# A change to a kernel

A Trainium2 kernel in raw Bass. Each change is traced through the code before it is run; then its result is given, and at the end why.

## The inputs

From the reference program:

~~~python
kernel_name = 'mk_pixart_seq_d4_seqx_r8_919e9a'
~~~

The reference program's inputs, by name, type and shape:

~~~text
x: float32 [8, 256, 128]
cond_1024: float32 [8, 128]
ctx_768: float32 [8, 1601, 96]
L0_xcond_ln1_w: float32 [128]
L0_xcond_ln1_b: float32 [128]
L0_xcond_g1_w: float32 [128, 128]
L0_xcond_g1_b: float32 [128]
L0_xcond_b1_w: float32 [128, 128]
L0_xcond_b1_b: float32 [128]
L0_xcond_ln2_w: float32 [128]
L0_xcond_ln2_b: float32 [128]
L0_xcond_g2_w: float32 [128, 128]
L0_xcond_g2_b: float32 [128]
L0_xcond_b2_w: float32 [128, 128]
L0_xcond_b2_b: float32 [128]
L0_xcond_sa_wq: float32 [128, 1024]
L0_xcond_sa_wkv: float32 [128, 2048]
L0_xcond_sa_wo: float32 [1024, 128]
L0_xcond_sa_bo: float32 [128]
L0_xcond_ca_lnc_w: float32 [96]
L0_xcond_ca_lnc_b: float32 [96]
L0_xcond_ca_wq: float32 [128, 1024]
L0_xcond_ca_wkv: float32 [96, 2048]
L0_xcond_ca_wo: float32 [1024, 128]
L0_xcond_ca_bo: float32 [128]
L0_xcond_ff_w1: float32 [128, 512]
L0_xcond_ff_b1: float32 [512]
L0_xcond_ff_w2: float32 [512, 128]
L0_xcond_ff_b2: float32 [128]
L1_xcond_W_ada: float32 [128, 768]
L1_xcond_b_ada: float32 [768]
L1_xcond_W_qkv: float32 [128, 384]
L1_xcond_b_qkv: float32 [384]
L1_xcond_W_proj: float32 [128, 128]
L1_xcond_b_proj: float32 [128]
L1_xcond_W_ctx: float32 [96, 128]
L1_xcond_b_ctx: float32 [128]
L1_xcond_W_q: float32 [128, 128]
L1_xcond_W_k: float32 [128, 128]
L1_xcond_W_v: float32 [128, 128]
L1_xcond_W_out: float32 [128, 128]
L1_xcond_b_out: float32 [128]
L1_xcond_W_fc1: float32 [128, 512]
L1_xcond_b_fc1: float32 [512]
L1_xcond_W_fc2: float32 [512, 128]
L1_xcond_b_fc2: float32 [128]
L2_xcond_n1_w: float32 [128, 256]
L2_xcond_n1_b: float32 [256]
L2_xcond_n2_w: float32 [128, 256]
L2_xcond_n2_b: float32 [256]
L2_xcond_n3_w: float32 [128, 256]
L2_xcond_n3_b: float32 [256]
L2_xcond_q1: float32 [128, 1024]
L2_xcond_k1: float32 [128, 1024]
L2_xcond_v1: float32 [128, 1024]
L2_xcond_o1_w: float32 [1024, 128]
L2_xcond_o1_b: float32 [128]
L2_xcond_q2: float32 [128, 1024]
L2_xcond_k2: float32 [96, 1024]
L2_xcond_v2: float32 [96, 1024]
L2_xcond_o2_w: float32 [1024, 128]
L2_xcond_o2_b: float32 [128]
L2_xcond_ff_w1: float32 [128, 1024]
L2_xcond_ff_b1: float32 [1024]
L2_xcond_ff_w2: float32 [512, 128]
L2_xcond_ff_b2: float32 [128]
L3_xcond_adaln_w: float32 [1152, 128]
L3_xcond_adaln_b: float32 [1152]
L3_xcond_qn_w: float32 [8]
L3_xcond_qn_b: float32 [8]
L3_xcond_kn_w: float32 [8]
L3_xcond_kn_b: float32 [8]
L3_xcond_ca_in_w: float32 [384, 128]
L3_xcond_ca_in_b: float32 [384]
L3_xcond_ca_out_w: float32 [128, 128]
L3_xcond_ca_out_b: float32 [128]
L3_xcond_cond_w: float32 [128, 96]
L3_xcond_cond_b: float32 [128]
L3_xcond_w1: float32 [512, 128]
L3_xcond_w3: float32 [512, 128]
L3_xcond_w2: float32 [128, 512]
~~~

## The kernel

This version passes the check below. Parts that the changes do not touch are left out, as marked.

~~~python
from contextlib import ExitStack
from dataclasses import dataclass
import concourse.bass as bass
from concourse import mybir
F32 = mybir.dt.float32
BF16 = mybir.dt.bfloat16
F16 = mybir.dt.float16
ALU = mybir.AluOpType
ACT = mybir.ActivationFunctionType
AX = mybir.AxisListType
P = 128
B, N, D = 8, 256, 128
M, DC = 1601, 96
H = 16
QT = N // P
CT = -(-M // P)
LAST = M - (CT - 1) * P
MP = CT * P
FF = 4
# ... lines 20 to 26 stand in the diff
        self.sub, self.wide, self.cross, self.rope, self.src, self.time = sub, wide, cross, rope, src, time
        self.heads = 2 if wide else 4
        self.units = H // self.heads
        self.keys = M if cross else N
        self.kt = -(-self.keys // P)
        self.pairs = -(-self.kt // 2)
        self.halves = 1 if wide else 2
        self.chunks = self.kt * self.halves
# ... lines 35 to 52 left out
    def wide_jobs(self):
# ... lines 54 to 57 left out
        if not self.cross:
            return op(0) + op(1) + [("low", 0, 0), ("low", 1, 0), ("max", (0, None), 0), ("max", (1, None), 0),
# ... lines 60 to 62 left out
        out = op(0) + op(1) + [("low", 0, 0)] + op(2) + [("low", 1, 0)]
        out += op(3) + [("low", 2, 0)] + maxima(0) + op(4) + [("low", 3, 0)] + maxima(1)
        out += vals[0:1] + [("low", 4, 0)] + maxima(2) + vals[1:2] + maxima(3)
# ... lines 66 to 71 left out
    def rows(self, t):
        return min(P, self.keys - t * P)
    def tiles(self, pair):
        return range(2 * pair, min(2 * pair + 2, self.kt))
    def chunks_of(self, pair):
# ... lines 77 to 83 stand in the diff
ATT = {**WIDE, **NARROW}
FFN = {2: 0, 5: 1, 8: 2, 11: 3}
END = 12
NARROW_AT = {s: i for i, s in enumerate(NARROW)}
ATTS = [ATT[s] for s in sorted(ATT)]
BEFORE = {s: ATTS[i - 1] for i, s in enumerate([*sorted(ATT), END]) if i}
def prelude(s):
# ... lines 91 to 93 left out
    t, before = ATT.get(s), BEFORE[s]
    if not before.wide:
        out += [("turn", s, q) for q in range(QT)] + [("back", s, 0)]
    out.append(("project", s, 0))
# ... lines 98 to 119 left out
    return kind not in QUIET
# ... lines 121 to 129 left out
def make_units():
    out, chunk, wide_at, narrow_at = [], 0, 0, 0
    for b in range(B // 2):
        for t in ATTS:
            for u in (2 * b, 2 * b + 1):
                for p in range(t.units):
                    out.append(Unit(len(out), t, u, p, chunk, wide_at, narrow_at))
                    chunk += t.chunks
                    wide_at += t.wide
                    narrow_at += not t.wide
    return out
UNITS = make_units()
LAST_UNIT = {(un.t.sub, un.u): un for un in UNITS if un.p == un.t.units - 1}
def sequence():
    out = []
    for b in range(B // 2):
        for t in ATTS:
            for u in (2 * b, 2 * b + 1):
                if t.sub == 0 and b:
                    out.append((END, u - 2))
                out.append((t.sub, u))
    return out + [(END, B - 2), (END, B - 1)]
PRELUDES = sequence()
ROPE_OPS = [(un.n, i) for un in UNITS if un.t.rope for i in range(un.t.ops)]
ROPE_AT = {one: r for r, one in enumerate(ROPE_OPS)}
CHUNKS = [(un, c) for un in UNITS for c in range(un.t.chunks)]
# ... lines 156 to 161 stand in the diff
    begins, ends, expanded, values_at, scores_at, scored, done = {}, {}, {}, {}, {}, {}, {}
    free = -500.0
    def put(time, *what):
        out.append((time, len(out), what))
    def place_prelude(s, u, begin):
        nonlocal free
        at = free
# ... lines 169 to 208 left out
    def place_jobs(un):
# ... lines 210 to 241 left out
        elif t.wide:
            for j, kind in enumerate(kinds):
                units, more = LEAD.get(kind, (0, 0.0))
                times[j] = first + units * t.time + more + 0.01 * j
        else:
            for j, kind in enumerate(kinds):
                times[j] = first - (0.3 if kind == "shift" else t.time - 0.2 - 0.01 * j)
        done["due", n] = times[t.shift_job]
        for j, kind in enumerate(kinds):
            if kind == "sum":
                last = un.p == t.units - 1
                at = values_at[n, t.pairs - 1] + (2.0 if last else 3.5 if t.cross else t.time + 0.6)
                put(at, "job", n, j)
                put(at + (1.5 if last else 3.0), "scale", n)
# ... lines 256 to 258 left out
                at = min(at, first - 0.0001 * (len(kinds) - j))
                at = max(at, floor + 0.0001 * j) if floor + 0.0001 * len(kinds) < first else at
            if kind == "val":
                if n >= 2:
# ... lines 263 to 269 stand in the diff
    for un in UNITS:
        t, n = un.t, un.n
        if un.p == 0:
            if t.sub == 0 and un.u >= 2:
# ... lines 274 to 278 left out
        for pair in range(t.pairs):
            values_at[n, pair] = clock + (pair + 0.6) * t.time / t.pairs
            put(values_at[n, pair], "values", n, pair)
        put(values_at[n, t.pairs - 1] + 0.0005, "close", n)
        clock += t.time
# ... lines 284 to 293 left out
def op_job(t, i):
    return t.jobs.index(("op", i, 0))
def holds(one):
    if one[0] == "pre":
        kind, sub, j = prelude(one[1])[one[3]]
        on_act = kind in ("ctx", "fold", "val", "back") or kind == "ff" and (FFN[sub] < 2 or j % 2 == 0)
# ... lines 300 to 306 stand in the diff
    return what[0] == "values" or what[0] == "job" and UNITS[what[1]].t.jobs[what[2]][0] == "sum"
class Plan:
    def __init__(self, static):
        self.parts, self.streams, self.begun = {}, {}, {}
        self.wide = [un for un in UNITS if un.t.wide]
        self.narrow = [un for un in UNITS if not un.t.wide]
        for time, i, one in static:
            place = {"pre": self.pre, "job": self.job, "scores": self.scores, "values": self.values,
                     "close": self.close, "scale": self.scale, "copy": self.copy, "expand": self.expand,
                     "mask": self.mask}[one[0]]
            place((time, i), one)
    def part(self, engine, stream, due, what, dur, deps, lat=0.1):
        self.parts[engine, what] = (dur, lat, deps)
        self.streams.setdefault(engine, {}).setdefault(stream, []).append((due, what))
    def chunk_parts(self, g):
        un, c = CHUNKS[g]
# ... lines 323 to 327 left out
    def pre(self, due, one):
        _, s, u, m = one
        kind, sub, j = prelude(s)[m]
        t, before = ATT.get(s), BEFORE.get(s)
# ... lines 332 to 367 left out
        elif kind in ("keys", "queries"):
# ... lines 369 to 419 left out
        elif kind == "ffout":
# ... lines 421 to 424 left out
            if u % 2 or s == END:
                on("SP", 1.4, pe, *([dve] if s == END else []), lat=4.0)
# ... lines 427 to 429 left out
        un, j = UNITS[one[1]], one[2]
        t, n = un.t, un.n
        kind, i, k = t.jobs[j]
# ... lines 433 to 439 left out
    def wide_job(self, due, one, un, t, n, j, kind, i, k, pe):
        at = un.wide_at
        w = N if i == 0 or not isinstance(i, int) else t.kc[i - 1][1]
        if kind == "op":
# ... lines 444 to 465 stand in the diff
            self.part("DVE", "low", due, one, 0.1 + w * 0.0028, [("ACT", ("job", n, op_job(t, i)))])
        elif kind == "max":
            deps = [("DVE", ("job", n, t.jobs.index(("low", k + 1, 0)))), ("DVE", ("job", n, t.jobs.index(("low", 0, 0))))]
            self.part("PE", "max", due, one, 0.21 if t.cross else 0.3, deps, 0.2)
# ... lines 470 to 478 left out
        elif kind == "val":
            back = 2 if t.cross else VS_SLOTS
# ... lines 481 to 502 left out
        old = self.narrow[un.narrow_at - 1] if un.narrow_at else None
# ... lines 504 to 508 left out
    def scores(self, due, one):
        g = one[1]
        un, c = CHUNKS[g]
        t, n = un.t, un.n
        deps = []
# ... lines 514 to 520 left out
        deps = [("PE", one)]
# ... lines 522 to 526 left out
        un = UNITS[n]
        t = un.t
        deps = [("ACT", ("scores", un.chunk + c)) for c in t.chunks_of(pair)]
# ... lines 530 to 539 left out
        self.part("PE", "values", due, one, 0.43 * tiles, deps, 0.25)
# ... lines 541 to 548 left out
        un = UNITS[n]
        deps = [("PE", ("values", n, un.t.pairs - 1))]
# ... lines 551 to 556 left out
        un = UNITS[one[1]]
        self.part("POOL", "scale", due, one, 0.75, [("DVE", ("job", un.n, un.t.sum_job)), ("ACT", ("close", un.n))])
    def copy(self, due, one):
        un = UNITS[one[1]]
        self.part("SP", "copy", due, one, 1.4, [("ACT", ("job", un.n, un.t.last_op))], 2.2)
    def expand(self, due, one):
        un = UNITS[one[1]]
        deps = []
# ... lines 565 to 572 left out
        un = UNITS[one[1]]
        deps = [("SP", ("expand", un.n))]
# ... lines 575 to 594 left out
                    if e == "PE" and in_tiles(what) != tiled:
# ... lines 596 to 675 left out
ROPE_COLS = max(w for t in ATTS if t.rope for _, w in t.kc)
X_COLS = max(X_WIDE, X_NARROW, N_MOD * P)
class Count:
    def __init__(self, sem, steps, credit=0):
        self.sem, self.credit, self.base, self.total = sem, credit, {}, 0
# ... lines 681 to 683 left out
    def at(self, key, c=0):
        return self.base[key] + c + self.credit
def build(nc, a):
    with ExitStack() as ctx:
        def sb(name, shape, dt=F32):
            return ctx.enter_context(nc.sbuf_tensor(name, shape, dt))
# ... lines 690 to 700 left out
        rope_cos = sb("rope_cos", [P, M])
# ... lines 702 to 734 left out
        region = sb("region", [P, X_COLS])
        kop_few = sb("kop_few", [P, 2, 2, N], F16)
        cop_few = sb("cop_few", [P, 2, 2, N], F16)
        x_cop = sb("x_cop", [P, 2, 2, MP], F16)
# ... lines 739 to 747 stand in the diff
        max_cols = sb("max_cols", [P, QT, 32], F16)
        ident_half = sb("ident_half", [P, P], F16)
        probs = sb("probs", [P, PROBS, BANK])
        o_inv = sb("o_inv", [P, 2, N])
# ... lines 752 to 755 left out
        nk = sb("nk", [P, NK_SLOTS, MP], F16)
        nq = sb("nq", [P, NK_SLOTS, N], F16)
        qm = sb("qm", [P, QM_SLOTS, 4, N], F16)
# ... lines 759 to 775 left out
        scores = psum("scores", [P, SLOTS, BANK])
        ring = psum("ring", [P, RING, BANK])
# ... lines 778 to 783 left out
        def per_unit(name, of, credit=0):
            return Count(sem(name), [(un.n, of(un)) for un in UNITS], credit)
        def per_prelude(name, of, credit=0):
            return Count(sem(name), [((s, u), of(s, u)) for s, u in PRELUDES], credit)
        def kinds_of(kind, n=1):
            return lambda s, u: n * sum(k == kind for k, _, _ in prelude(s))
# ... lines 790 to 799 stand in the diff
        c_in = [per_unit(f"c_in{z}", lambda un, z=z: 32 * (un.t.wide and un.n % 2 == z)) for z in range(2)]
        max_ready = per_unit("max_ready", lambda un: 1)
        cols_ready = per_unit("cols_ready", lambda un: 1)
        scores_full = per_unit("scores_full", lambda un: un.t.chunks)
        exp_done = per_unit("exp_done", lambda un: un.t.chunks)
        av_done = per_unit("av_done", lambda un: un.t.pairs)
        weight_step = per_unit("weight_step", lambda un: un.t.adds(un.t.pairs - 1) if un.t.wide else 0)
        wide_out = per_unit("wide_out", lambda un: int(un.t.wide))
        o_copied = per_unit("o_copied", lambda un: 1)
        stage_in = [per_unit(f"stage_in{z}", lambda un, z=z: 32 * (un.t.wide and un.wide_at % 2 == z))
                    for z in range(2)]
        v_in = [per_unit(f"v_in{z}", lambda un, z=z: 16 * (un.t.wide and un.wide_at % 2 == z)) for z in range(2)]
        wo_in = per_unit("wo_in", lambda un: 16 * (un.t.wide and un.p == 0))
        nk_in = [per_unit(f"nk_in{z}", lambda un, z=z: 48 * (not un.t.wide and un.narrow_at % NK_SLOTS == z))
                 for z in range(NK_SLOTS)]
        nq_in = [per_unit(f"nq_in{z}", lambda un, z=z: 48 * (not un.t.wide and un.narrow_at % NK_SLOTS == z))
                 for z in range(NK_SLOTS)]
        masked = per_unit("masked", lambda un: int(not un.t.wide))
# ... lines 818 to 847 left out
        waited_sp, waited_dve, waited_pe, waited_pool, waited_act = (
            sem(f"waited_{name}") for name in ("sp", "dve", "pe", "pool", "act"))
# ... lines 850 to 852 left out
        def bank(one):
            return RING_AT[one][1]
# ... lines 855 to 857 left out
        def release(one):
            return slot_free[bank(one)].sem, 1
        def taken(one):
            r = slot_free[bank(one)]
            return r.sem, r.at("all", RING_AT[one][2] + 1)
# ... lines 863 to 866 left out
        def item_of(s, u, kind, j=0):
# ... lines 868 to 875 left out
        def norms_before(s, m):
            return sum(kind == "stats" for kind, _, _ in prelude(s)[:m])
        def splits_before(s, m):
            return sum(kind in ("keys", "queries") for kind, _, _ in prelude(s)[:m])
# ... lines 880 to 883 left out
        def rope_width(n, i):
            return UNITS[n].t.kc[i - 1][1] if i else N
        def rope_value(count, r):
            n, i = ROPE_OPS[r]
# ... lines 888 to 899 stand in the diff
            return (x_cop if un.t.cross else cop_few)[:, un.n % 2, :, :]
        def values_of(un):
            if un.t.wide:
                return x_v[:, un.wide_at % 2, :, :] if un.t.cross else v_few[:, un.wide_at % VS_SLOTS, :, :]
# ... lines 904 to 924 left out
        def wide_before(un):
            return next(o for o in UNITS if o.t.wide and o.wide_at == un.wide_at - 1)
        @block.sync
        def _(sp):
            for dst, src in ((cols[:, :], a["cols"]), (rows[:, :], a["rows"][:, 0:R_USED]), (ident, a["squares"][:, 0:P]),
# ... lines 930 to 932 left out
                sp.dma_start(dst, src).then_inc(const_in, 16)
# ... lines 934 to 936 left out
            def load_tokens(b):
                for u in (2 * b, 2 * b + 1):
                    sp.dma_start(x_in[:, u % 2, :, :], tokens[u, :, :, :]).then_inc(x_in_done.sem, 16)
            def load_context(u):
                whole = (CT - 1) * P
                sp.dma_start(ctx_in[:, 0:CT - 1, :], context[u, 0:whole, :].rearrange("(t p) d -> p t d", p=P))\
                    .then_inc(ctx_in_done.sem, 16)
                sp.dma_start(ctx_in[0:LAST, CT - 1, :], context[u, whole:M, :]).then_inc(ctx_in_done.sem, 16)
            def load_weights(un):
                z, blob = un.wide_at % 2, a[f"wide{un.t.sub}"]
                to = stage[:, z, :]
                src = blob[un.p, :, 0:SQS]
                sp.dma_start(to[:, W_Q:W_Q + P].rearrange("p (h c) -> p h c", h=2),
# ... lines 950 to 960 stand in the diff
            def load_value_weights(un):
                z, blob = un.wide_at % 2, a[f"wide{un.t.sub}"]
                sp.dma_start(v_stage[:, z, :], blob[un.p, :, SV:SV + P]).then_inc(v_in[z].sem, 16)
            def load_output_weights(un):
                blob = a[f"wide{un.t.sub}"]
                w = SO if un.t.rope else SQS
                sp.dma_start(wo_stage[:, :, :], blob[:, :, w:w + P].rearrange("g p c -> p g c")).then_inc(wo_in.sem, 16)
            def load_hidden_weights(l):
                w = 512 if l < 2 else 1024
                sp.dma_start(ff1_w[:, 0:w // P, :].rearrange("p f d -> p (f d)"), a["ff1_w"][:, FF1_AT[l]:FF1_AT[l] + w])\
                    .then_inc(ff_in.sem, 16)
                sp.dma_start(ff2_w[:, :, :].rearrange("p f d -> p (f d)"), a["ff2_w"][:, l * FF * P:(l + 1) * FF * P])\
# ... lines 973 to 975 left out
            def wait(what):
                sp.wait_ge(*what)
                sp.sem_inc(waited_sp, 1)
            def program():
                for one in ORDER_OF["SP"]:
# ... lines 981 to 992 left out
                    elif one[0] == "copy":
# ... lines 994 to 996 left out
                        for h in range(2):
                            part = slice(64 * h, 64 * h + 64)
                            sp.dma_start(cop[part, h, 0:un.t.keys], kop[part, h, 0:un.t.keys]).then_inc(c_in[z].sem, 16)
                    elif one[0] == "expand":
                        un = UNITS[one[1]]
                        s, u, z = un.t.sub, un.u, un.narrow_at % NK_SLOTS
                        if un.narrow_at >= NK_SLOTS:
                            old = narrow_before(un, NK_SLOTS)
                            wait((scores_full.sem, scores_full.at(old.n, old.t.chunks)))
                        if un.p == 0:
                            wait(taken(item_of(s, u, "queries")))
                        k, q = split_of(s, u, "keys"), split_of(s, u, "queries")
                        part = slice(32 * un.p, 32 * un.p + 32)
                        for block_, of_k, of_q in ((1, 0, 0), (2, 1, 0), (3, 0, 1)):
                            to = slice(32 * block_, 32 * block_ + 32)
                            sp.dma_start(nq[to, z, :], q[part, of_q, :]).then_inc(nq_in[z].sem, 16)
                        for block_, of_k, of_q in ((1, 0, 0), (2, 1, 0), (3, 0, 1)):
                            to = slice(32 * block_, 32 * block_ + 32)
                            sp.dma_start(nk[to, z, 0:un.t.keys], k[part, of_k, 0:un.t.keys]).then_inc(nk_in[z].sem, 16)
                    elif one[0] == "pre":
# ... lines 1017 to 1033 left out
                        if kind == "ffout" and s == END:
                            wait((x_out_ready.sem, x_out_ready.at((END, u), 1)))
                            sp.dma_start(result[u, :, :, :], x_out[:, u % 2, :, :]).then_inc(x_out_sent[u % 2].sem, 16)
# ... lines 1037 to 1048 left out
            for n in range(4):
# ... lines 1050 to 1053 left out
                sp.dma_start(narrow_w[:, n, W_NV, :], spread[:, n, NV:NV + P]).then_inc(narrow_in, 16)
# ... lines 1055 to 1068 left out
        def _(pool):
# ... lines 1070 to 1089 left out
            def program():
                def pre(one):
# ... lines 1092 to 1100 left out
                    elif kind == "ctx" and j == 4:
                        pool.wait_ge(*full(("pre", s, u, m - 1)))
                        for k, (op, by) in enumerate(((ALU.subtract, ctx_mv[:, :, 0]), (ALU.mult, ctx_rstd[:, :]))):
                            if k:
                                pool.wait_ge(ctx_norm_ready.sem, ctx_norm_ready.at((s, u), 1))
                            else:
                                pool.sem_inc(waited_pool, 1)
# ... lines 1108 to 1113 left out
                    elif kind == "stats":
# ... lines 1115 to 1117 left out
                        pool.tensor_tensor(var[:, :], mv[:, :, 1], eps[:, 0:QT], ALU.add).then_inc(var_ready.sem, 1)
# ... lines 1119 to 1127 left out
                    elif kind == "val" and j == 0 and ATT[s].cross:
                        pool.wait_ge(*full(one))
                        pool.sem_inc(waited_pool, 1)
# ... lines 1131 to 1151 left out
                def divide(un):
                    pool.wait_ge(*taken(("job", un.n, un.t.sum_job)))
                    pool.wait_ge(o_copied.sem, o_copied.at(un.n, 1))
                    pool.tensor_tensor(attn[:, un.p, :], attn[:, un.p, :], o_inv[:, un.wide_at % 2, :], ALU.mult)\
                        .then_inc(wide_out.sem, 1)
                def mask_queries(un):
                    z = un.narrow_at % NK_SLOTS
                    pool.wait_ge(nq_in[z].sem, nq_in[z].at(un.n, 48))
                    if un.narrow_at >= QM_SLOTS:
                        old = narrow_before(un, QM_SLOTS)
                        pool.wait_ge(scores_full.sem, scores_full.at(old.n, old.t.chunks))
                    pool.tensor_tensor(qm[:, un.narrow_at % QM_SLOTS, :, :], nq[:, z, :].unsqueeze(1).broadcast_to([P, 4, N]),
                                       head_mask[:, :].unsqueeze(2).broadcast_to([P, 4, N]), ALU.mult)\
                        .then_inc(masked.sem, 1)
                def sines(n, i):
# ... lines 1167 to 1173 stand in the diff
                        pre(one)
                    elif one[0] == "sines":
                        sines(one[1], one[2])
                    elif one[0] == "mask":
# ... lines 1178 to 1184 left out
        def _(pe):
# ... lines 1186 to 1195 left out
            def program():
                def stored(s, u, m):
                    pe.wait_ge(*taken(("pre", s, u, m)))
                def pre(one):
# ... lines 1200 to 1232 left out
                    elif kind == "back":
                        for half in latest([("pre", s, u, m - QT + q) for q in range(QT)]):
                            pe.wait_ge(*taken(half))
# ... lines 1236 to 1318 left out
                def wide_job(one):
# ... lines 1320 to 1326 left out
                    if un.p == 0 and (j == 0 or kind == "val" and i == 0):
                        stored(t.sub, u, len(prelude(t.sub)) - 1)
                        if t.sub == 1:
                            for turned in latest([("pre", 1, u, m) for m in of_kind(1, "ctx")]):
                                pe.wait_ge(*taken(turned))
                    if j == 0:
                        pe.wait_ge(stage_in[w_at].sem, stage_in[w_at].at(n, 32))
                    if kind == "max":
                        if t.rope:
                            pe.wait_ge(low_done.sem, low_done.at(n, k + 2))
                        else:
                            pe.wait_ge(*taken(("job", n, op_job(t, k + 1))))
# ... lines 1339 to 1349 left out
                    elif kind == "op":
                        a0, w = t.kc[i - 1]
                        last = mm(out[:, 0:w], stage[0:t.dk, w_at, W_K:W_K + P], src[0:t.dk, a0:a0 + w], True, True)
                    elif kind == "max":
                        h, q = i
                        a0, w = t.kc[k]
# ... lines 1356 to 1371 left out
                def narrow_job(one):
# ... lines 1373 to 1375 left out
                    if j == 0:
                        pe.wait_ge(nk_in[z].sem, nk_in[z].at(n, 48))
                        pe.sem_inc(waited_pe, 1)
# ... lines 1379 to 1387 left out
                    else:
                        h, q = i
                        a0, w = t.kc[k]
# ... lines 1391 to 1394 left out
                def make_scores(g):
# ... lines 1396 to 1398 left out
                    if c == 0:
                        pe.wait_ge(*taken(("job", n, t.shift_job)))
                        if t.wide:
                            pe.wait_ge(c_in[z].sem, c_in[z].at(n, 32))
                            pe.sem_inc(waited_pe, 1)
# ... lines 1404 to 1416 left out
                    last.then_inc(scores_full.sem, 1)
                def weigh_values(n, pair):
                    un = UNITS[n]
                    t = un.t
                    if pair == 0:
                        if t.wide:
                            pe.wait_ge(*taken(("job", n, t.last_val)))
                        elif un.p == 0:
                            vals = [m for m, (kind, _, _) in enumerate(prelude(t.sub)) if kind == "val"]
                            for one in latest([("pre", t.sub, un.u, m) for m in vals]):
                                pe.wait_ge(*taken(one))
# ... lines 1428 to 1456 left out
        def _(act):
# ... lines 1458 to 1460 left out
            def copy(out, src, **kw):
                return act.activation(out, src, ACT.Identity, **kw)
            def program():
# ... lines 1464 to 1473 left out
                def pre(one):
# ... lines 1475 to 1484 left out
                    if kind == "keys" and j == 0 and (s, u) == (3, 0) or kind == "fold" and j == 0:
                        act.wait_ge(bias_ready.sem, bias_ready.at((1, 0), 1))
                        act.sem_inc(waited_act, 1)
                    act.wait_ge(*full(one))
                    out = ring[:, bank(one), :]
                    if kind == "ctx":
                        a0 = (j % 4) * BANK
# ... lines 1492 to 1497 left out
                    elif kind in ("keys", "queries"):
                        a0, w = (0, N) if kind == "queries" else ATT[s].kc[j]
# ... lines 1500 to 1528 left out
                    last.then_inc(*release(one))
                def wide_job(one):
# ... lines 1531 to 1535 left out
                    if kind == "val":
                        act.wait_ge(*full(one))
                        store_values(t, values_of(un), ring[:, bank(one), :], *t.vjobs[i], False).then_inc(*release(one))
                        return
                    if kind == "shift":
                        act.wait_ge(*full(one))
                        for h, row in ((0, slice(64, 65)), (1, slice(0, 1))):
                            last = copy(qop[row, z, 2 + h, :], ring[row, bank(one), 0:N])
# ... lines 1544 to 1549 stand in the diff
                    made = operand(un, i)
                    for h in range(2):
                        part = slice(64 * h, 64 * h + 64)
                        if i == 0:
                            for to in (slice(0, 64), slice(64, 128)):
                                last = copy(qop[to, z, h, :], made[part, 0:N])
                        else:
                            a0, w = t.kc[i - 1]
                            last = copy(kop_of(un)[part, h, a0:a0 + w], made[part, 0:w])
                    last.then_inc(op_high.sem, 1)
# ... lines 1560 to 1570 stand in the diff
                        return
                    act.wait_ge(*full(one))
                    for h in range(4):
                        last = copy(qm[0:32, un.narrow_at % QM_SLOTS, h, :], ring[0:32, bank(one), 0:N], scale=head_mask[0:32, h:h + 1])
                    last.then_inc(*release(one))
                def columns(n):
                    un = UNITS[n]
                    if un.t.wide and un.wide_at:
                        old = wide_before(un)
                        act.wait_ge(*full(("job", old.n, old.t.shift_job)))
                        act.sem_inc(waited_act, 1)
                    elif not un.t.wide and un.narrow_at:
                        old = narrow_before(un, 1)
                        act.wait_ge(*full(("job", old.n, old.t.shift_job)))
                        act.sem_inc(waited_act, 1)
# ... lines 1586 to 1591 left out
                    copy(to, src, scale=1.0 / SHIFT).then_inc(cols_ready.sem, 1)
                def exps(g):
                    un, c = CHUNKS[g]
                    t, n = un.t, un.n
                    act.wait_ge(scores_full.sem, scores_full.at(n, c + 1))
# ... lines 1597 to 1605 left out
                def close(n):
# ... lines 1607 to 1610 left out
                    copy(attn[:, un.p, :], o_acc[:, 0:N]).then_inc(o_copied.sem, 1)
# ... lines 1612 to 1626 left out
        def _(dve):
            for r in range(RING):
                dve.sem_inc(slot_free[r].sem, 1)
# ... lines 1630 to 1636 left out
            dve.tensor_scalar(nk[0:32, :, :].rearrange("p z k -> p (z k)"), shift_row[0:32, :].broadcast_to([32, NK_SLOTS * MP]),
                              SHIFT, None, ALU.mult).then_inc(init_done, 1)
# ... lines 1639 to 1643 left out
            dve.tensor_tensor(mod_raw, mod_psum, wide_cols(C_MODB, N_MOD), ALU.add).then_inc(mod_step, 1)
            dve.wait_ge(mod_step, 2)
            dve.tensor_scalar(mod_scale, mod_raw[:, 0:24:2, :], 1.0, None, ALU.add).then_inc(mod_step, 1)
# ... lines 1647 to 1649 left out
            dve.tensor_tensor(mod_scale, mod_scale, wide_cols(C_LNB, 12), ALU.mult).then_inc(mod_step, 1)
            dve.wait_ge(mod_step, 4)
            dve.tensor_tensor(by_mod[:, 1:24:2, :], mod_scale, mod_raw[:, 1:24:2, :], ALU.add).then_inc(mod_step, 1)
            dve.wait_ge(mod_step, 5)
            def program():
                def gate_of(u, s):
                    return gate_rows[:, u % 2, s - 9, :].unsqueeze(1).broadcast_to([P, QT, P])
                def load(u):
                    if u >= 2:
                        dve.wait_ge(x_out_ready.sem, x_out_ready.at((END, u - 2), 1))
                        dve.sem_inc(waited_dve, 1)
                    dve.wait_ge(x_in_done.sem, x_in_done.at((0, u - u % 2), 32))
                    dve.tensor_copy(x[:, u % 2, :, :], x_in[:, u % 2, :, :]).then_inc(x_done.sem, 1)
                def tokens(one):
# ... lines 1664 to 1668 left out
                    if t.sub >= 9:
                        dve.tensor_tensor(xn[:, :, :], y, gate_of(u, t.sub), ALU.mult).then_inc(y_gated.sem, 1)
                        dve.wait_ge(y_gated.sem, y_gated.at((s, u), 1))
                        y = xn[:, :, :]
                    dve.tensor_tensor(to, to, y, ALU.add).then_inc(*release(one))
                def norm(one):
# ... lines 1675 to 1678 left out
                    else:
                        done = [i for i, (k, _, _) in enumerate(prelude(s)[:m]) if k in ("project", "ffout")]
                        dve.wait_ge(*taken(("pre", s, u, done[-1])))
                    dve.sem_inc(waited_dve, 1)
# ... lines 1683 to 1686 left out
                    dve.sem_inc(waited_dve, 1)
# ... lines 1688 to 1699 left out
                def modulate(one, sub):
                    _, s, u, m = one
                    dve.wait_ge(*full(one))
                    dve.tensor_scalar(h_t[:, u % 2, :], ring[:, bank(one), 0:N], mod_flat[:, u, 2 * sub:2 * sub + 1],
                                      mod_flat[:, u, 2 * sub + 1:2 * sub + 2], ALU.mult, ALU.add).then_inc(*release(one))
                tiles = [(t, P if t < CT - 1 else LAST) for t in range(CT)]
                def context(one, j):
                    _, s, u, m = one
                    if j == 0:
                        dve.wait_ge(ctx_in_done.sem, ctx_in_done.at((s, u), 32))
                        dve.sem_inc(waited_dve, 1)
# ... lines 1711 to 1714 left out
                        dve.sem_inc(waited_dve, 1)
# ... lines 1716 to 1729 left out
                def gate(one):
                    _, s, u, m = one
                    dve.wait_ge(*full(one))
                    dve.tensor_copy(gate_rows[:, u % 2, :, :], ring[:, bank(one), 0:3 * P].rearrange("p (a d) -> p a d", a=3))\
                        .then_inc(*release(one))
                def headnorm(one, j):
# ... lines 1736 to 1740 left out
                    if one[0] == "second":
                        dve.wait_ge(hn_rstd_ready.sem, hn_rstd_ready.at((s, u), 2))
                        dve.tensor_tensor(hn[:, :, :], hn_cen[:, :, :], spread_(hn_rstd), ALU.mult).then_inc(hn_step.sem, 1)
# ... lines 1744 to 1746 left out
                    if j == 1:
                        dve.tensor_copy(n_t[:, u % 2, :], ring[:, r, 0:N]).then_inc(*release(one))
                        return
                    dve.tensor_copy(hn[:, :, :], ring[:, r, 0:N].rearrange("p (h d) -> p h d", d=8)).then_inc(*release(one))
                    dve.wait_ge(*taken(one))
                    dve.tensor_reduce(hn_sum[:, :], hn[:, :, :], AX.X, ALU.add).then_inc(hn_step.sem, 1)
# ... lines 1753 to 1759 left out
                    dve.tensor_reduce(hn_var[:, :], hn_sq[:, :, :], AX.X, ALU.add).then_inc(hn_step.sem, 1)
                def feed_forward(one, sub, j):
# ... lines 1762 to 1765 left out
                    dve.wait_ge(*taken(("pre", s, u, m - 1)))
# ... lines 1767 to 1771 left out
                    last.then_inc(*release(one))
                def ff_output(one, sub):
# ... lines 1774 to 1776 left out
                    if s != END:
                        dve.tensor_tensor(x[:, u % 2, :, :], x[:, u % 2, :, :], y, ALU.add).then_inc(*release(one))
                        return
                    dve.tensor_tensor(xn[:, :, :], y, gate_of(u, sub), ALU.mult).then_inc(*release(one))
                    dve.wait_ge(*taken(one))
                    if u >= 2:
                        dve.wait_ge(x_out_sent[u % 2].sem, x_out_sent[u % 2].at((END, u - 2), 16))
                    dve.tensor_tensor(x_out[:, u % 2, :, :], x[:, u % 2, :, :], xn[:, :, :], ALU.add).then_inc(x_out_ready.sem, 1)
                def low_half(one, kind, j):
                    _, s, u, m = one
                    a0, w = (0, N) if kind == "queries" else ATT[s].kc[j]
# ... lines 1788 to 1790 left out
                    dve.scalar_tensor_tensor(to[:, 1, a0:a0 + w], ring[:, bank(one), 0:w],
                                             narrow_b[:, col, NARROW_AT[s]:NARROW_AT[s] + 1], to[:, 0, a0:a0 + w],
                                             ALU.add, ALU.subtract).then_inc(*release(one))
                def turn(one, q):
# ... lines 1795 to 1799 left out
                    dve.tensor_tensor(o_rows[:, q, :].rearrange("p (h d) -> p h d", d=8), out[:, :, 0:8],
                                      sums_inv[:, q, :].unsqueeze(2).broadcast_to([P, H, 8]), ALU.mult)\
                        .then_inc(*release(one))
# ... lines 1803 to 1834 left out
                def low_parts(un, i):
# ... lines 1836 to 1838 left out
                    for h in range(2):
# ... lines 1840 to 1842 left out
                        else:
                            a0, w = t.kc[i - 1]
                            last = dve.tensor_tensor(kop[other, h, a0:a0 + w], v[part, 0:w], kop[part, h, a0:a0 + w],
                                                     ALU.subtract)
                    if t.rope:
# ... lines 1848 to 1875 stand in the diff
                        h, q = i
                        dve.wait_ge(*full(one))
                        w = t.kc[k][1]
                        at = 1 - h if t.wide else h
                        if q is None:
                            src = ring[:, bank(one), 0:QT * w].rearrange("p (q k) -> p q k", q=QT)
                            dst = max_part[:, n % 2, 2 * at:2 * at + 2, 0]
                        else:
                            src, dst = ring[:, bank(one), 0:w], max_part[:, n % 2, 2 * at + q, k:k + 1]
                        dve.tensor_reduce(dst, src, AX.X, ALU.max).then_inc(*release(one))
                    elif kind == "shift":
                        shifts(un)
                    elif kind == "sum":
                        invert(one, un)
                def shifts(un):
                    t, n = un.t, un.n
                    if n >= 2:
                        dve.wait_ge(cols_ready.sem, cols_ready.at(n - 2, 1))
                        dve.sem_inc(waited_dve, 1)
                    for done in latest([("job", n, j) for j, (kind, _, _) in enumerate(t.jobs) if kind == "max"]):
                        dve.wait_ge(*taken(done))
# ... lines 1897 to 1899 left out
                def invert(one, un):
                    if un.wide_at >= 2:
                        dve.wait_ge(wide_out.sem, wide_out.at(wide_before(wide_before(un)).n, 1))
                    dve.wait_ge(*full(one))
                    dve.reciprocal(o_inv[:, un.wide_at % 2, :], ring[:, bank(one), 0:N]).then_inc(*release(one))
# ... lines 1905 to 2008 left out
    for n, one in enumerate(narrow):
# ... lines 2010 to 2052 left out
~~~

## The check

Each version is built for the chip and then run in the instruction-level simulator with its race detector on. The run must end, and the outputs must be finite and agree with the reference within bounds. A version can fail by a data race, a semaphore race, a deadlock, NaN or inf, wrong values, a read of memory that it has not written, or a refusal by the build. The simulator fills memory that was never written with NaN and refuses most reads of bytes that still belong to an earlier tile.

## Change 1, to the kernel above

~~~diff
--- before.py
+++ after.py
@@ -20,7 +20,7 @@
 BANK = 512
 RING, SLOTS, PROBS = 4, 3, 8
 STAY = 1.0
-NK_SLOTS, QM_SLOTS, VS_SLOTS = 3, 2, 4
+NK_SLOTS, QM_SLOTS, VS_SLOTS, TURNS = 3, 2, 4, 3
 EPS0, EPS1 = 1e-5, 1e-6
 class Attention:
     def __init__(self, sub, wide, cross, rope=False, src=None, time=0.0):
@@ -77,7 +77,7 @@
         return range(2 * pair * self.halves, min(2 * pair + 2, self.kt) * self.halves)
     def adds(self, pair):
         return 1 + 2 * pair - (pair == self.pairs - 1 and self.kt % 2)
-WIDE = {0: Attention(0, True, False, rope=True, time=8.0), 1: Attention(1, True, True, rope=True, time=28.0),
+WIDE = {0: Attention(0, True, False, rope=True, time=8.0), 1: Attention(1, True, True, rope=True, time=26.0),
         6: Attention(6, True, False, time=7.0), 7: Attention(7, True, True, time=26.0)}
 NARROW = {3: Attention(3, False, False, time=6.0), 4: Attention(4, False, True, src=0, time=21.0),
           9: Attention(9, False, False, time=6.0), 10: Attention(10, False, True, src=1, time=21.0)}
@@ -156,6 +156,7 @@
 AFTER = {"load": 1.5, "stats": 4.5, "ln": 1.2, "ctx": 1.0, "gate": 1.0, "fold": 1.2, "keys": 1.0, "val": 1.2, "turn": 1.2,
          "back": 1.2, "project": 1.5, "ff": 0.2, "ffout": 1.5, "hn": 2.0, "queries": 1.2}
 LEAD = {"op": (-2, 0.30), "low": (-2, 0.90), "max": (-1, 0.20), "shift": (-1, 0.28), "val": (0, 0.24)}
+TURN_TIME = 6.0
 CLASS = {"op": "op", "low": "op", "max": "max", "shift": "shift", "val": "val", "sum": "sum"}
 def make_order():
     out = []
@@ -263,7 +264,7 @@
                     at = max(at, values_at[n - 2, UNITS[n - 2].t.pairs - 1] + 0.0001)
                 at = min(at, value - 0.0001 * (len(kinds) - j))
             done[CLASS[kind], n] = at
-            put(at, "job", n, j)
+            put(at - TURN_TIME * (kind == "op" and t.rope), "job", n, j)
             if t.wide and j == t.last_low:
                 put(at, "copy", n)
     clock, host = 0.0, free
@@ -300,7 +301,9 @@
         return "ACT" if on_act else "DVE", one
     t, j = UNITS[one[1]].t, one[2]
     kind, i, k = t.jobs[j]
-    if kind == "op" and not t.rope:
+    if kind == "op" and t.rope:
+        return "ACT", ("raw", one[1], i)
+    if kind == "op":
         return "DVE", ("job", one[1], t.jobs.index(("low", i, 0)))
     return "ACT" if kind in ("shift", "val") else "DVE", one
 def in_tiles(what):
@@ -444,22 +447,28 @@
             deps = self.inputs(un) if j == 0 else []
             if j == 0 and at >= 2:
                 old = self.wide[at - 2]
-                deps += [("SP", ("job", old.n, old.t.last_op)), ("PE", ("scores", old.chunk + old.t.chunks - 1))]
+                deps.append(("SP", ("job", old.n, old.t.last_op)))
+                if not t.rope:
+                    deps.append(("PE", ("scores", old.chunk + old.t.chunks - 1)))
             self.part("PE", "op", due, one, 0.1 + w * 0.00155, deps, 0.2)
             made = pe
             if t.rope:
                 at = ROPE_AT[n, i]
-                old = ROPE_OPS[at - 2] if at >= 2 else None
+                old = ROPE_OPS[at - TURNS] if at >= TURNS else None
                 raw, swap, turn, add = (("ACT", ("raw", n, i)), ("SP", ("swap", n, i)), ("POOL", ("sines", n, i)),
                                         ("DVE", ("turned", n, i)))
-                self.part("ACT", "raw", due, raw[1], 0.13 + w * 0.0009, [pe, *([("SP", ("swap", *old))] if old else [])])
-                self.part("SP", "swap", due, swap[1], 1.4, [raw, *([("DVE", ("turned", *old))] if old else [])], 2.4)
                 low = [("DVE", ("job", old[0], UNITS[old[0]].t.jobs.index(("low", old[1], 0))))] if old else []
-                self.part("DVE", "rope", due, one, 0.1 + w * 0.0011, [raw, *low])
+                self.part("ACT", "raw", due, raw[1], 0.13 + w * 0.0009, [pe, *low])
+                self.part("SP", "swap", due, swap[1], 1.4, [raw], 2.4)
+                self.part("DVE", "rope", due, one, 0.1 + w * 0.0011, [swap])
                 self.part("POOL", "sines", due, turn[1], 0.2 + w * 0.0021, [swap])
                 self.part("DVE", "turned", due, add[1], 0.1 + w * 0.0011, [turn, ("DVE", one)])
                 made = add
-            self.part("ACT", "op", due, one, 1.5 if i == 0 else 0.25 + w * 0.0019, [made])
+            deps = [made]
+            if t.rope and i == 0 and un.wide_at >= 2:
+                old = self.wide[un.wide_at - 2]
+                deps.append(("PE", ("scores", old.chunk + old.t.chunks - 1)))
+            self.part("ACT", "op", due, one, 1.5 if i == 0 else 0.25 + w * 0.0019, deps)
             if j == t.last_op:
                 self.part("SP", "load", due, one, 1.4, [pe], 2.5)
         elif kind == "low":
@@ -739,9 +748,8 @@
         v_few = sb("v_few", [P, VS_SLOTS, QT, P])
         qop = sb("qop", [P, 2, 4, N], F16)
         weight_sum = sb("weight_sum", [P, 2, N])
-        raw = sb("raw", [P, 2, ROPE_COLS])
-        swapped = sb("swapped", [P, 2, ROPE_COLS])
-        turned = sb("turned", [P, 2, ROPE_COLS])
+        raw = sb("raw", [P, TURNS, ROPE_COLS])
+        swapped = sb("swapped", [P, TURNS, ROPE_COLS])
         max_part = sb("max_part", [P, 2, 8, 4])
         max_of = sb("max_of", [P, 2, 8])
         pair_cols = sb("pair_cols", [P, QT, 65], F16)
@@ -790,10 +798,10 @@
         job_full = Count(sem("job_full"), [("all", len(RING_AT))])
         slot_free = [Count(sem(f"slot_free{r}"), [("all", BANK_USES[r])], 1) for r in range(RING)]
         rope_ops = lambda un: un.t.ops if un.t.rope else 0
-        raw_ready = per_unit("raw_ready", rope_ops)
-        swap_in = [per_unit(f"swap_in{z}", lambda un, z=z: 32 * sum(ROPE_AT[un.n, i] % 2 == z for i in range(rope_ops(un))))
-                   for z in range(2)]
+        swap_in = [per_unit(f"swap_in{z}", lambda un, z=z: 32 * sum(ROPE_AT[un.n, i] % TURNS == z for i in range(rope_ops(un))))
+                   for z in range(TURNS)]
         sines_done = per_unit("sines_done", rope_ops)
+        cosines_done = per_unit("cosines_done", rope_ops)
         rope_done = per_unit("rope_done", rope_ops)
         low_done = per_unit("low_done", rope_ops)
         op_high = per_unit("op_high", lambda un: un.t.ops if un.t.wide else 0)
@@ -888,12 +896,12 @@
             return count.sem, count.at(n, i + 1)
         def operand(un, i):
             if un.t.rope:
-                return turned[:, ROPE_AT[un.n, i] % 2, :]
+                return raw[:, ROPE_AT[un.n, i] % TURNS, :]
             return ring[:, bank(("job", un.n, op_job(un.t, i))), :]
         def swap_value(r):
             n, i = ROPE_OPS[r]
-            count = swap_in[r % 2]
-            return count.sem, count.at(n, 32 * sum(ROPE_AT[n, k] % 2 == r % 2 for k in range(i + 1)))
+            count = swap_in[r % TURNS]
+            return count.sem, count.at(n, 32 * sum(ROPE_AT[n, k] % TURNS == r % TURNS for k in range(i + 1)))
         def kop_of(un):
             return (x_kop if un.t.cross else kop_few)[:, un.n % 2, :, :]
         def cop_of(un):
@@ -950,11 +958,8 @@
                              src[:, SQ:SK].rearrange("p (h c) -> p h c", h=2)[:, :, 0:64]).then_inc(stage_in[z].sem, 16)
                 sp.dma_start(to[:, W_K:W_K + P], src[:, SK:SV]).then_inc(stage_in[z].sem, 16)
             def swap_pairs(n, i):
-                z, w = ROPE_AT[n, i] % 2, rope_width(n, i)
-                if ROPE_AT[n, i] >= 2:
-                    sp.wait_ge(*rope_value(rope_done, ROPE_AT[n, i] - 2))
-                    sp.sem_inc(waited_sp, 1)
-                sp.wait_ge(raw_ready.sem, raw_ready.at(n, i + 1))
+                z, w = ROPE_AT[n, i] % TURNS, rope_width(n, i)
+                sp.wait_ge(*taken(("job", n, op_job(UNITS[n].t, i))))
                 sp.sem_inc(waited_sp, 1)
                 for k in range(2):
                     sp.dma_start(swapped[k:P:2, z, 0:w], raw[1 - k:P:2, z, 0:w]).then_inc(swap_in[z].sem, 16)
@@ -1167,7 +1172,7 @@
                     r, w = ROPE_AT[n, i], rope_width(n, i)
                     a0 = UNITS[n].t.kc[i - 1][0] if i else 0
                     pool.wait_ge(*swap_value(r))
-                    v = swapped[:, r % 2, 0:w]
+                    v = swapped[:, r % TURNS, 0:w]
                     pool.tensor_tensor(v, v, rope_sin[:, a0:a0 + w], ALU.mult).then_inc(sines_done.sem, 1)
                 for one in ORDER_OF["POOL"]:
                     if one[0] == "pre":
@@ -1544,6 +1549,10 @@
                         last.then_inc(*release(one))
                         return
                     if t.rope:
+                        if i == 0 and un.wide_at >= 2:
+                            old = wide_before(wide_before(un))
+                            act.wait_ge(scores_full.sem, scores_full.at(old.n, old.t.chunks))
+                            act.sem_inc(waited_act, 1)
                         act.wait_ge(rope_done.sem, rope_done.at(n, i + 1))
                     else:
                         act.wait_ge(*full(one))
@@ -1560,11 +1569,11 @@
                 def take_raw(n, i):
                     r, w = ROPE_AT[n, i], rope_width(n, i)
                     one = ("job", n, op_job(UNITS[n].t, i))
-                    if r >= 2:
-                        act.wait_ge(*swap_value(r - 2))
+                    if r >= TURNS:
+                        act.wait_ge(*rope_value(low_done, r - TURNS))
                         act.sem_inc(waited_act, 1)
                     act.wait_ge(*full(one))
-                    copy(raw[:, r % 2, 0:w], ring[:, bank(one), 0:w]).then_inc(raw_ready.sem, 1)
+                    copy(raw[:, r % TURNS, 0:w], ring[:, bank(one), 0:w]).then_inc(*release(one))
                 def shift_queries(one):
                     un = UNITS[one[1]]
                     if un.t.jobs[one[2]][0] != "shift":
@@ -1848,28 +1857,25 @@
                         last.then_inc(low_done.sem, 1)
                     else:
                         last.then_inc(*release(("job", n, op_job(t, i))))
-                def cosines(one, un, i):
+                def cosines(un, i):
                     n, r = un.n, ROPE_AT[un.n, i]
                     a0, w = (0, N) if i == 0 else un.t.kc[i - 1]
-                    if r >= 2:
-                        dve.wait_ge(*rope_value(low_done, r - 2))
-                        dve.sem_inc(waited_dve, 1)
-                    dve.wait_ge(raw_ready.sem, raw_ready.at(n, i + 1))
-                    dve.tensor_tensor(turned[:, r % 2, 0:w], ring[:, bank(one), 0:w], rope_cos[:, a0:a0 + w], ALU.mult)\
-                        .then_inc(*release(one))
+                    dve.wait_ge(*swap_value(r))
+                    v = raw[:, r % TURNS, 0:w]
+                    dve.tensor_tensor(v, v, rope_cos[:, a0:a0 + w], ALU.mult).then_inc(cosines_done.sem, 1)
                 def add_sines(n, i):
                     r, w = ROPE_AT[n, i], rope_width(n, i)
-                    dve.wait_ge(*taken(("job", n, op_job(UNITS[n].t, i))))
+                    dve.wait_ge(cosines_done.sem, cosines_done.at(n, i + 1))
                     dve.sem_inc(waited_dve, 1)
                     dve.wait_ge(sines_done.sem, sines_done.at(n, i + 1))
-                    v = turned[:, r % 2, 0:w]
-                    dve.tensor_tensor(v, v, swapped[:, r % 2, 0:w], ALU.add).then_inc(rope_done.sem, 1)
+                    v = raw[:, r % TURNS, 0:w]
+                    dve.tensor_tensor(v, v, swapped[:, r % TURNS, 0:w], ALU.add).then_inc(rope_done.sem, 1)
                 def job(one):
                     un, j = UNITS[one[1]], one[2]
                     t, n = un.t, un.n
                     kind, i, k = t.jobs[j]
                     if kind == "op" and t.rope:
-                        cosines(one, un, i)
+                        cosines(un, i)
                     elif kind == "low":
                         low_parts(un, i)
                     elif kind == "max":
~~~

### Trace

1. Hunks in diff order.
   - `TURNS = 3` is added, and sub 1's `time` goes from 28.0 to 26.0.
   - `TURN_TIME = 6.0` is added, and rope `op` jobs are put 6.0 earlier.
   - `holds` names ACT `("raw", n, i)` as the holder of a rope op's ring bank.
   - `wide_job` in the plan: PE drops the scores dependency for rope units, and raw/swap/rope/op get new dependencies.
   - Buffers: `raw` and `swapped` go to three slots, and `turned` goes away.
   - Semaphores: `raw_ready` goes, `cosines_done` comes, and `swap_in` grows to three.
   - `operand` and `swap_value` index `raw` and `% TURNS`.
   - `swap_pairs` waits on `taken(...)`, and `sines` uses three slots.
   - ACT op 0 gains a wait on `scores_full`.
   - `take_raw` waits on `low_done` and releases the ring bank.
   - `cosines` and `add_sines` work in place in `raw`, and `job` calls `cosines(un, i)`.

2. Space. Before, three buffers of 2 slots gave 6 × ROPE_COLS fp32. After, two buffers of 3 slots give the same 6. Growth is zero. Semaphores: minus `raw_ready`, plus `cosines_done`, plus one `swap_in`, so one more in all. The total is not printed, but one more is a small step against the 256 the Trainium skill gives.

3. First trips of the raw slots. Sub 0 has keys N = 256, so 2 ops per unit; sub 1 has 1601 keys in four chunks, so 5 ops. r = 0, 1, 2 take slots 0, 1, 2 with no `low_done` wait. At r = 3 ACT runs `act.wait_ge(*rope_value(low_done, r - TURNS))`, hence low_done for r = 0, then `sem_inc`, then the `full` wait, then the copy into slot 0. Who still uses slot 0 from r = 0? The swap DMA, DVE cosines, DVE add, ACT op copies and DVE low. The low is planned on the ACT op, which waits `rope_done`; the add waits `sines_done` and `cosines_done`; both of those wait `swap_value(0)`. The low's own wait on the ACT op is in left-out lines, which the change does not touch, and low reads the high half that ACT wrote. On that basis low_done of r = 0 comes after every user of the slot. At the last op, r = 447 (112 per pair of samples, four pairs), the slot is 0 and the wait is for r = 444, also slot 0.

4. `swapped`, slot r % 3. The old guard `rope_value(rope_done, ROPE_AT[n, i] - 2)` on SP is gone. Can swap r = 3 overwrite slot 0 while add r = 0 reads it? The swap now waits `taken(("job", n, op_job(...)))`, whose release is `copy(raw...).then_inc(*release(one))`. That copy was issued behind low_done r = 0, which follows the add. Closed through ACT's release.

5. In-place cosine. DVE multiplies `raw` where it stands, so the pair swap must have read the original. `cosines` waits `swap_value(r)`. Each op posts two DMAs of 16 on `swap_in[r % 3]`, and the value counts 32 per op on that slot through op i. Could increments of swap r + 3 fill the count early? Swap r + 3 waits raw r + 3, which waits low_done r, which follows the add of r and so both waiters. Only the two DMAs of r can meet it. The Trainium skill says only the full DMA increment means all data landed; 32 is the full count for both. Closed.

6. Order inside DVE. The Trainium skill warns that DVE's drain does not make same-engine read-after-write safe. The add reads `raw` after the cosine wrote it, and `dve.wait_ge(cosines_done.sem, cosines_done.at(n, i + 1))` stands before it, with `cosines` incrementing that semaphore. It then has `sem_inc` and `wait_ge(sines_done...)`, so two waits do not stack on one instruction. Both operands start at partition 0, so the two-input quadrant warning is not met. The later low reads `raw` behind the ACT op, hence behind `rope_done`.

7. Ring bank. Previously DVE's cosine was the last ring reader; now only `take_raw` reads the bank. `operand` for rope returns `raw[...]`, so neither the ACT op nor low touches the ring, and low's rope branch increments `low_done` only. One release per bank use: the cosine's release was removed and the copy's added. `holds` returns `("raw", one[1], i)`, which matches the part key `("raw", n, i)`. Closed.

8. qop/kop reuse. PE op 0 of a rope unit no longer has to follow the scores of wide unit wide_at − 2, and it may run about 6 earlier. ACT then writes `qop[to, z, h, :]` and `kop_of(un)[part, ...]`, read by those old scores. New code: `if i == 0 and un.wide_at >= 2`, wait `scores_full.at(old.n, old.t.chunks)`, then `sem_inc`, then the `rope_done` wait. Does the slot match? `kop_of` uses `un.n % 2` and old is wide_at − 2. Narrow runs are 2 × 4 × 2 = 16 units, an even number, so n and wide_at keep the same parity and the old user of the slot is wide_at − 2 or earlier. Ops 1 to 4 come after op 0 in ACT's stream, and ACT is strict FIFO. DVE low follows each ACT op. The cop DMA is planned after `last_op`. The old unit's maxima and shift precede its scores on PE, so the wait covers them too. First b > 0 unit of sub 0: wide_at = 64, old is wide_at 62 in sub 7; the wait is satisfiable, as that unit is long scheduled.

9. x_kop for sub 1's first units may share `region` with the narrow buffers; the layout lines are left out. The ACT wait is on scores of sub 0's last units, which come after the narrow units of the earlier pair in chunk order. Nothing printed opens a gap.

10. Deadlock. Could PE ops fill the four ring banks while raw waits for low? For a sub 1 unit with base r, op 0 on ACT waits for old scores; raw r + 1 and r + 2 copy without op 0, but raw r + 3 waits low r. PE ops r + 3 and r + 4 can hold two banks meanwhile; a third or fourth would have to come from the next unit's ops, due one `t.time` later. The plan states each of these waits: raw on low of `at - TURNS`, swap on raw, rope on swap, sines on swap, turned on sines and rope, op on turned and old scores. Emitted orders come from a plan that carries these waits and the new holder, so a cycle among them would have to arise in the left-out choice lines. Rope ops shift by one constant, so their stream order by r holds; the clamp lines on `done` are unseen.

11. Leftover names: no printed line uses `raw_ready` or the `turned` buffer after the change; PE's `turned` is a loop variable. `cosines` loses `one`, and its call loses it too. rope widths 0:w match in copy, swap, sine, cosine and add, so no unwritten column is read.

12. Weighing. No fault was found. The riskiest new access is ACT's early write of `qop` and `kop`, closed by the `scores_full` wait at i == 0; next is the in-place cosine, closed by `swap_value(r)`. The remaining risk is a slot deadlock in the unseen scheduler lines. The forecast is a pass.

Verdict before the run: it passes the check (chance of passing: 83 in 100).

### Result

The version passed the check.

## Why change 1 passed

A near version failed with a data race:

~~~text
PsumBankConflict: PSUM bank conflict (core 0): PE WRITE(ring) and the earlier Activation READ(ring) both use PSUM bank 4, partitions 0-31, and nothing orders them: the earlier instruction is Activation instruction #2 and engine PE is only synchronized with Activation instructions through #1.
Prior Instruction I-60799 : ACT Activation wait:S[job_full]>=2 out=[dt.float32@raw_set:[[1203, 128], [1, 256]]] in=[dt.float32@ring_set+512:[[2048, 128], [1, 256]], 0, 1, 0] func=ActivationFunctionType.Identity  update:S[raw_ready]++1
[cut]
~~~

From that version to this one:

~~~diff
--- before.py
+++ after.py
@@ -78,5 +78,5 @@
     def adds(self, pair):
         return 1 + 2 * pair - (pair == self.pairs - 1 and self.kt % 2)
-WIDE = {0: Attention(0, True, False, rope=True, time=8.0), 1: Attention(1, True, True, rope=True, time=28.0),
+WIDE = {0: Attention(0, True, False, rope=True, time=8.0), 1: Attention(1, True, True, rope=True, time=26.0),
         6: Attention(6, True, False, time=7.0), 7: Attention(7, True, True, time=26.0)}
 NARROW = {3: Attention(3, False, False, time=6.0), 4: Attention(4, False, True, src=0, time=21.0),
@@ -799,5 +799,4 @@
         slot_free = [Count(sem(f"slot_free{r}"), [("all", BANK_USES[r])], 1) for r in range(RING)]
         rope_ops = lambda un: un.t.ops if un.t.rope else 0
-        raw_ready = per_unit("raw_ready", rope_ops)
         swap_in = [per_unit(f"swap_in{z}", lambda un, z=z: 32 * sum(ROPE_AT[un.n, i] % TURNS == z for i in range(rope_ops(un))))
                    for z in range(TURNS)]
@@ -961,5 +960,5 @@
             def swap_pairs(n, i):
                 z, w = ROPE_AT[n, i] % TURNS, rope_width(n, i)
-                sp.wait_ge(raw_ready.sem, raw_ready.at(n, i + 1))
+                sp.wait_ge(*taken(("job", n, op_job(UNITS[n].t, i))))
                 sp.sem_inc(waited_sp, 1)
                 for k in range(2):
@@ -1575,6 +1574,5 @@
                         act.sem_inc(waited_act, 1)
                     act.wait_ge(*full(one))
-                    copy(raw[:, r % TURNS, 0:w], ring[:, bank(one), 0:w]).then_inc(raw_ready.sem, 1)
-                    act.sem_inc(*release(one))
+                    copy(raw[:, r % TURNS, 0:w], ring[:, bank(one), 0:w]).then_inc(*release(one))
                 def shift_queries(one):
                     un = UNITS[one[1]]
~~~

The easiest place to break is the hand-back of the ring bank in `take_raw`. The change moves it there from DVE, because ACT's copy is now the last reader of the bank before PE reuses it. The line that keeps it right is `copy(raw[:, r % TURNS, 0:w], ring[:, bank(one), 0:w]).then_inc(*release(one))`: the increment belongs to the reading instruction and fires when that instruction completes.

The near version put `raw_ready` on the copy and followed it with a separate `act.sem_inc(*release(one))`. Its message names Activation I-60799, a read at `ring_set+512` updating `S[raw_ready]`. It says PE's write to the same bank "is only synchronized with Activation instructions through #1" while the copy is #2. So the trailing increment did not cover the copy. The PSUM page of the Trainium skill gives the same rule: an increment on a trailing sequencer instruction is no completion signal. Message and page agree.

With the copy's one update spent on the release, `raw_ready` goes and SP waits `taken(...)` instead, which also proves that `raw` is written. Buffer reuse then chains through `low_done` of `r - TURNS`, and `qop` and `kop` through the new `scores_full` wait.

The trace in hindsight. The forecast was right. Steps 4 and 7 decide it: they quote the copy's attached release and count one release per bank use. Neither says why attachment matters, which is what the near version's race shows.

The counts hold: 112 rope ops per pair give 448, so the last is r = 447 in slot 0, guarded by 444; each narrow run has 16 units, two runs or 32 units per pair, which gives even parity; six slots before and after. The message's row step of 1203 fits three slots of 401 columns.

Step 3's and step 6's order of low after the ACT op, step 9's region layout and step 10's scheduler rest on left-out lines or a guess. The pass settles the deadlock doubt and shows no race in this build; it settles nothing about the chip.

To carry over. When a change makes another engine the last reader of a PSUM bank, check that the release increment is attached to that reading instruction itself or to a later compute instruction of that engine, not to a separate semaphore increment issued after it with no wait on that read and no drain between.
